# A change to a kernel

A Trainium2 kernel in raw Bass. Each change is traced through the code before it is run; then its result is given, and at the end why.

## The inputs

From the reference program:

~~~python
kernel_name = 'mk_cond_resid_d2_seqx_r4_969e3c'
~~~

The reference program's inputs, by name, type and shape:

~~~text
x: float32 [2, 1024, 256]
fside_Bx8_0: float32 [2, 8]
condB_sharedgateprob: float32 [2]
itok_B_0_2: int32 [2]
L0_cond_Wg: float32 [8, 256, 1024]
L0_cond_Wu: float32 [8, 256, 1024]
L0_cond_Wd: float32 [8, 1024, 256]
L0_cond_Sg: float32 [256, 1024]
L0_cond_Su: float32 [256, 1024]
L0_cond_Sd: float32 [1024, 256]
L1_cond_W1: float32 [256, 64]
L1_cond_b1: float32 [64]
L1_cond_v: float32 [64]
~~~

## The kernel

This version passes the check below. Parts that the changes do not touch are left out, as marked.

~~~python
import itertools
from contextlib import ExitStack
from math import prod
import concourse.bass as bass
from concourse import mybir
F32 = mybir.dt.float32
F32R = mybir.dt.float32r
I32 = mybir.dt.int32
ALU = mybir.AluOpType
ACT = mybir.ActivationFunctionType
AX_X = mybir.AxisListType.X
P = 128
# ... lines 13 to 17 left out
def cond_resid_kernel(nc, x, fside, shared_gate, prompt_type, Wg, Wu, Wd, Sg, Su, Sd, W1, b1, v, out):
    B, S, D = x.shape
# ... lines 20 to 26 left out
    PAIR = 2
# ... lines 28 to 44 left out
    NG = len(groups)
# ... lines 46 to 53 left out
    with ExitStack() as ctx:
# ... lines 55 to 137 left out
        before = sb("before", [P, P])
        after = sb("after", [P, P])
# ... lines 140 to 231 left out
        xT_copied = sem("xT_copied")
# ... lines 233 to 236 left out
        xs_split = [sem(f"xs_split{b}") for b in range(B)]
# ... lines 238 to 378 left out
        FIRST_TURN, LAST_TURN = NU + 2, NG - 1
# ... lines 380 to 388 left out
        ROUNDED = ((1, 2, 0, 4, 5, 7, 6, 3), (1, 2, 7, 6, 4, 5, 3))
        COPIED = (1, 2, 4)
# ... lines 391 to 512 left out
        def _(pool):
# ... lines 514 to 589 left out
            def parts_lo():
                pool.wait_ge(gu0_hi_done, 3)
                nc.gpsimd.tensor_tensor(w0_parts[:, 1], raw[:, 0, 3:8, 0:P], w0_parts[:, 0].bitcast(F32),
                                        ALU.subtract).then_inc(gu0_split, 1)
# ... lines 594 to 617 left out
                for m, compare in ((blk_before, ALU.is_gt), (blk_after, ALU.is_lt), (blk_same, ALU.is_equal)):
                    const(nc.gpsimd.tensor_scalar(m[:], to[:], lane[:, 0:1], None, compare))
                const(nc.gpsimd.tensor_scalar(blk_pick[:], blk_same[:], first_lane[:, 0:1], None, ALU.mult))
            def blanks():
                for side in range(NT):
                    const(nc.gpsimd.memset(v_sb[(1 - side) * A:(2 - side) * A, side:side + 1], 0.0))
                const(nc.gpsimd.iota(pos_i[:], pattern=[[P, NJ]], base=0, channel_multiplier=1))
                const(nc.gpsimd.tensor_copy(pos[:], pos_i[:]))
            def flags():
                pool.wait_ge(l1_loaded, (2 + 2 * NT) * 16)
                const(nc.gpsimd.tensor_copy(ptype[:], ptype_i[:]))
                const(nc.gpsimd.tensor_scalar(is_pre[:], ptype[:], 0.0, None, ALU.is_equal))
                const(nc.gpsimd.tensor_scalar(is_post[:], ptype[:], 1.0, None, ALU.is_equal))
                const(nc.gpsimd.tensor_scalar(w_before[:], is_post[:], -1.0, 1.0, ALU.mult, ALU.add))
                const(nc.gpsimd.tensor_scalar(w_after[:], is_pre[:], -1.0, 1.0, ALU.mult, ALU.add))
                const(nc.gpsimd.tensor_tensor(w_self[:], is_pre[:], is_post[:], ALU.add))
            def biases():
                for flag, w in ((f_before, w_before), (f_after, w_after), (f_self, w_self)):
                    const(nc.gpsimd.tensor_scalar(flag[:], w[:], 1.0, -NEG_INF, ALU.subtract, ALU.mult))
                const(nc.gpsimd.tensor_tensor(cnt_slope[:], w_before[:], w_after[:], ALU.subtract))
                const(nc.gpsimd.tensor_scalar(cnt_rest[:], w_after[:], float(S - 1), None, ALU.mult))
                const(nc.gpsimd.tensor_tensor(cnt_rest[:], cnt_rest[:], w_self[:], ALU.add))
            def mask_of(b):
                one = slice(b, b + 1)
                const(nc.gpsimd.tensor_scalar(cnt[:, b, :], pos[:], cnt_slope[:, one], cnt_rest[:, one],
                                              ALU.mult, ALU.add))
                const(nc.gpsimd.tensor_scalar(mask[:, b, :], ident[:], w_self[:, one], None, ALU.mult))
                const(nc.gpsimd.tensor_scalar(mask_part[:], before[:], w_before[:, one], None, ALU.mult))
                const(nc.gpsimd.tensor_tensor(mask[:, b, :], mask[:, b, :], mask_part[:], ALU.add))
            def mask_after(b):
                const(nc.gpsimd.tensor_scalar(mask_part[:], after[:], w_after[:, b:b + 1], None, ALU.mult))
                const(nc.gpsimd.tensor_tensor(mask[:, b, :], mask[:, b, :], mask_part[:], ALU.add))
            def block_masks(b):
                one = slice(b, b + 1)
                for m, one_way, other_way in ((blk_mask, blk_before, blk_after), (blk_mask_to, blk_after, blk_before)):
                    const(nc.gpsimd.tensor_scalar(m[:, b, :], one_way[:], w_before[:, one], None, ALU.mult))
                    const(nc.gpsimd.tensor_scalar(blk_part[:], other_way[:], w_after[:, one], None, ALU.mult))
                    const(nc.gpsimd.tensor_tensor(m[:, b, :], m[:, b, :], blk_part[:], ALU.add))
            def mask_ends(b):
                for m in (mask[:, b, :], blk_mask[:, b, :], blk_mask_to[:, b, :]):
                    const(nc.gpsimd.tensor_scalar(m, m, 1.0, -NEG_INF, ALU.subtract, ALU.mult))
            def wide_mask():
                const(nc.gpsimd.tensor_copy(ident_r[:], ident[:]))
                const(nc.gpsimd.tensor_tensor(mask_wide[:], mask[:, 1, :].unsqueeze(1).broadcast_to([P, BANK // P, P]),
                                              zero[:, 0:1].unsqueeze(2).broadcast_to([P, BANK // P, P]), ALU.add))
            def make_gates():
                pool.wait_ge(gates_loaded, 2 * 16)
                nc.gpsimd.tensor_scalar(sg_rest[:], sg[:], -1.0, 1.0, ALU.mult, ALU.add).then_inc(gate_step, 1)
                nc.gpsimd.tensor_copy(gates[:, :, E:NEXP], sg[:].unsqueeze(2)).then_inc(gate_step, 1)
                pool.wait_ge(gate_step, 2)
                nc.gpsimd.tensor_tensor(gates[:, :, 0:E], probs[:], sg_rest[:].unsqueeze(2).broadcast_to([P, B, E]),
                                        ALU.mult).then_inc(gate_step, 1)
            split_first()
            combine_pair(0)
# ... lines 672 to 679 stand in the diff
                    combine_one(5)
                elif n % PAIR == 0 and n and n + PAIR < NU:
                    combine_pair(n // PAIR + 1)
                if n < PAIR:
                    split_d(n)
                k = n // PAIR - 1
                if n % PAIR == 0:
                    if k >= 1:
                        rest_d(k)
                    if k >= 1:
                        rest_td(k - 1)
                elif k >= 0:
                    sums_d(k)
            last = NU // PAIR - 1
            rest_d(last)
            rest_td(last - 1)
            sums_d(last)
            rest_td(last)
            def rest_carry(b, n):
                half = slice(n * BANK, (n + 1) * BANK)
                pool.wait_ge(carry_exp, b * NJ + (n + 1) * BANK // P)
                nc.gpsimd.tensor_tensor(carry_low[b][:], carry[b][:, half], low_carry[:, 0:1].broadcast_to([P, BANK]),
                                        ALU.mult).then_inc(carry_masked, 1)
                pool.wait_ge(carry_masked, b * NT + n + 1)
                pool.wait_ge(carry_rounded, b * NT + n + 1)
                nc.gpsimd.tensor_tensor(carry_r[b][:, half], carry_low[b][:], carry_r[b][:, half].bitcast(F32),
                                        ALU.add).then_inc(carry_done, 1)
            def sums_h(p):
                i = NU + p * PAIR
                pool.wait_ge(h_done[1], i + 1)
                pool.wait_ge(h_done[0], i + 1)
                if p:
                    pool.wait_ge(c_split["s2"], p)
                    pool.wait_ge(sum_made["s4"], p)
                nc.gpsimd.tensor_tensor(s3[:], a_own[:], a21[p % 2][:], ALU.subtract).then_inc(sum_made["s3"], 1)
                pool.wait_ge(sum_made["s3"], p + 1)
                pool.wait_ge(h_done[1], i + 2)
                nc.gpsimd.tensor_tensor(a21[p % 2][:], a21[p % 2][:], a_own[:], ALU.add).then_inc(sum_made["s1"], 1)
                pool.wait_ge(c_split["s3"], p + 1)
                nc.gpsimd.tensor_tensor(s3[:], a_own[:], s3[:], ALU.subtract).then_inc(sum_made["s2"], 1)
                pool.wait_ge(sum_made["s2"], p + 1)
                pool.wait_ge(h_done[0], i + 2)
                pool.wait_ge(c_split["a12"], p + 1)
                nc.gpsimd.tensor_tensor(a12[:], a12[:], s3[:], ALU.subtract).then_inc(sum_made["s4"], 1)
            def join():
                joins = [0]
                def joined_to(d, t, src):
                    dst = xT[:, 1, d, t * BANK:(t + 1) * BANK]
                    joins[0] += 1
                    nc.gpsimd.tensor_tensor(dst, dst, src, ALU.add).then_inc(joined, 1)
                    pool.wait_ge(joined, joins[0])
                pool.wait_ge(emptied, LAST_TURN - FIRST_TURN)
                joined_to(1, 0, xT[:, 1, 1, BANK:2 * BANK])
                pool.wait_ge(c_split["a12"], SPS + 1)
# ... lines 734 to 747 left out
            for b in range(B):
# ... lines 749 to 751 left out
                if b == 0:
                    for p in range(SPS):
# ... lines 754 to 781 left out
                        elif p in X1_SPLIT:
# ... lines 783 to 786 left out
                            k = X1_SPLIT.index(p)
# ... lines 788 to 790 left out
            pool.wait_ge(p_done[3], NG)
# ... lines 792 to 815 left out
        def _(act):
# ... lines 817 to 821 left out
            def copy_xT(b, *blocks):
                for t, k in blocks:
                    act.wait_ge(xT_done, (b * NT + t) * KD + k + 1)
                    nc.scalar.activation(xT[:, b, k, t * BANK:(t + 1) * BANK], acc[k][t][:],
                                         ACT.Copy).then_inc(xT_copied, 1)
            def round_x(b, q):
                if (b, q) == (1, ROUNDED[1][0]):
# ... lines 829 to 836 left out
            def round_w(n):
                act.wait_ge(t_step, sums_made(n))
                if n == 2:
                    act.wait_ge(p_done[3], 1)
                if n >= WR:
                    act.wait_ge(p_done[3], n - WR + 1)
                    act.wait_ge(wq_stored[n % WR], n // WR * 16)
                s, j = n // PAIR % RAWS, n % PAIR
                part = slice(2 if n == 1 else 0, NP)
                nc.scalar.activation(weights(n)[0][:, part, :], raw[:, s, 1 + part.start:8, j * P:(j + 1) * P],
                                     ACT.Copy).then_inc(gu_hi_done, 1)
# ... lines 848 to 858 left out
            def seed(i):
                act.wait_ge(p_done[1], i + 1)
                if i >= NU + 2:
                    act.wait_ge(h_done[0], i - 1)
                elif i >= 2:
                    act.wait_ge(h_split[0], i - 1)
                elif i == 1:
                    act.wait_ge(s_done[0], SQ[6] + 1)
                nc.scalar.activation(v_ps[i % 2][:], g_ps[:], ACT.Copy).then_inc(seeded, 1)
# ... lines 868 to 872 left out
            def keep_p7(i):
                act.wait_ge(p_done[7], i + 1)
                if i > 1:
                    act.wait_ge(up1_done, i - 1)
                nc.scalar.activation(p7_sb[:], e_ps[:], ACT.Copy).then_inc(p7_copied, 1)
            def keep_v(i):
                act.wait_ge(p_done[6], i + 1)
                if i > 1:
                    act.wait_ge(gate1_done, i - 1)
                nc.scalar.activation(v_part[:], v_ps[i % 2][:], ACT.Copy).then_inc(v_copied, 1)
            def gate_second(i):
                if i == 0:
                    act.wait_ge(p_done[4], 1)
                else:
                    act.wait_ge(gate1_done, i)
                    act.wait_ge(h_done[1], i)
                nc.scalar.activation(silu1[:], gate1[:] if i else e_ps[:], ACT.Silu).then_inc(silu1_done, 1)
            def round_h(t, i):
                act.wait_ge(h_done[t], i + 1)
                if i >= HB:
                    act.wait_ge(down_done[t], i - HB + 1)
                nc.scalar.activation(h_hi[t][:, i % HB, :], h_of(t, i), ACT.Copy).then_inc(h_hi_done[t], 1)
# ... lines 895 to 954 left out
            def exp_carry(b, blocks):
                act.wait_ge(dve_l1, DVE_L1["bias", b])
                for j in blocks:
                    n, at = j * P // BANK, slice(j * P % BANK, j * P % BANK + P)
                    src = carry[b][:, j * P:(j + 1) * P]
                    if b == 0:
                        act.wait_ge(max_copied, n + 1)
                    else:
                        act.wait_ge(max_done, b * NT + n + 1)
                        src = MAXB[b][n][:, at]
                    nc.scalar.activation(carry[b][:, j * P:(j + 1) * P], src, ACT.Exp,
                                         bias=carry_bias[:, b, j:j + 1]).then_inc(carry_exp, 1)
            def round_carry(b, n):
                half = slice(n * BANK, (n + 1) * BANK)
                act.wait_ge(carry_exp, b * NJ + (n + 1) * BANK // P)
                act.wait_ge(max_done, (b + 1) * NT)
                nc.scalar.activation(carry_r[b][:, half], carry[b][:, half], ACT.Copy,
                                     scale=carry_sign[:, 0:1]).then_inc(carry_rounded, 1)
            def exp_probs(b, blocks):
                act.wait_ge(col_ready, b + 1)
                for j in blocks:
                    n, at = j * P // BANK, slice(j * P % BANK, j * P % BANK + P)
                    src = probT[b][:, j, :]
                    if b == 0:
                        act.wait_ge(dve_l1, DVE_L1[f"parg{n}", b])
                    else:
                        act.wait_ge(mask_added, n + 1)
                        src = MAXB[b][n][:, at]
                    nc.scalar.activation(probT[b][:, j, :], src, ACT.Exp,
                                         bias=score_col[:, b, j:j + 1]).then_inc(prob_done, 1)
            def first_bank(k):
                if k == 0:
                    tanh(0, 0)
                elif k == 1:
                    copy_col(0)
                elif k in (6, 7):
                    copy_max(k - 6)
            def second_bank(k):
                if k == 1:
                    copy_row(0)
            round_x(0, 1)
            round_x(0, 2)
            act.wait_ge(xT_done, KD + 1)
            nc.scalar.activation(X21[0], acc[0][1][:], ACT.Copy).then_inc(xs_hi_done[0], 1)
            act.wait_ge(xs_split[0], 1)
            copy_xT(0, BLOCK[1])
            round_x(0, 4)
            act.wait_ge(staged_g[0], 16)
            nc.scalar.activation(weights(1)[0][:, 0:2, :], raw[:, 0, 1:3, P:PAIR * P], ACT.Copy).then_inc(gu1_hi_done, 1)
            act.wait_ge(xs_split[0], 2)
            copy_xT(0, BLOCK[2])
            gate_first(0)
            round_x(0, 5)
            act.wait_ge(xs_split[0], ROUNDED[0].index(4) + 1)
# ... lines 1009 to 1047 stand in the diff
                    round_td(0)
                if i % PAIR:
                    round_td(i // PAIR)
                else:
                    round_d(i // PAIR)
            def even(i, p):
                if p:
                    round_c("s1", p - 1)
                    round_c("s2", p - 1)
                seed(i + 1)
                gate_second(i)
                first_bank(L1_STEP.get(i))
                if p:
                    round_c("s4", p - 1)
                gate_first(i + 1)
                if p == SPS:
                    round_c("s3", p)
                keep_p7(i + 1)
                round_c("a11", p)
                keep_v(i + 1)
                second_bank(L1_STEP.get(i))
            def odd(i, p):
                if p < SPS:
                    round_c("s3", p)
                if i + 1 < NG:
                    seed(i + 1)
                if p == SPS:
                    act.wait_ge(c_used["a11"], SPS)
                    nc.scalar.activation(res[:], P_BANK["a11"], ACT.Copy).then_inc(p1_kept, 1)
                gate_second(i)
                if i + 1 < NG:
                    gate_first(i + 1)
                round_c("a22", p)
                if i + 1 < NG:
                    keep_p7(i + 1)
                round_c("a12", p)
                if i + 1 < NG:
                    keep_v(i + 1)
            for p in range(SPS + 1):
                even(NU + p * PAIR, p)
                odd(NU + p * PAIR + 1, p)
            halves = [range(n * BANK // P, (n + 1) * BANK // P) for n in range(NT)]
            exp_blocks(0)
            for n in range(NT):
                exp_carry(0, halves[n])
                round_carry(0, n)
                exp_probs(0, halves[n])
            act.wait_ge(c_used["s4"], SPS)
            act.wait_ge(prob_done, NJ)
            copy_sum(0)
            tanh(1, 0)
            tanh(1, 1)
            half = slice(NJ // 2, NJ)
            nc.scalar.activation(prob_hi[:, half, :], probT[0][:, half, :], ACT.Copy).then_inc(prob_hi_done, 1)
            copy_col(1)
# ... lines 1103 to 1109 left out
            exp_probs(1, halves[0])
            round_carry(1, 1)
            exp_probs(1, halves[1])
            b, blocks = SCALED[0], PARTS[SCALED[0]][SCALED[1]]
            act.wait_ge(dve_l1, DVE_L1[f"rden{blocks.start}", b])
            act.wait_ge(pool_done, b * NJ + blocks.stop)
            for i in blocks:
                nc.scalar.activation(x2[:, b, i, :], POOLED[i % len(POOLED)][:, 0:D], ACT.Copy,
                                     scale=rden[:, b, i:i + 1]).then_inc(scaled, 1)
        @block.vector
        def _(dve):
            nc.vector.memset(blank[:].bitcast(F32), 0.0).then_inc(blank_ready, 1)
            def half_of(b, t, k):
                return xT[:, b, k, t * BANK:(t + 1) * BANK]
            def combine_x(b, q):
                a11, a12, a21, a22 = (half_of(b, t, k) for t in range(NT) for k in range(KD))
                if b:
                    dve.wait_ge(xs_split[0], len(ROUNDED[0]))
                    dve.wait_ge(x_turned, KD * NT)
                dst = sum_of(b, q)
                if q == 5:
                    ins = nc.vector.scalar_tensor_tensor(out=dst, in0=a22 if b else acc[1][1][:], scalar=-1.0, in1=a21,
                                                         op0=ALU.mult, op1=ALU.subtract)
                elif q == 7:
                    ins = nc.vector.tensor_tensor(dst, a11, a21 if b else acc[0][1][:], ALU.subtract)
                elif q == 6:
                    dve.wait_ge(s_done[b], SQ[5] + 1)
                    ins = nc.vector.scalar_tensor_tensor(out=dst, in0=sum_of(b, 5), scalar=-1.0, in1=a11,
                                                         op0=ALU.mult, op1=ALU.subtract)
                else:
                    dve.wait_ge(s_done[b], SQ[6] + 1)
                    ins = nc.vector.tensor_tensor(dst, a12, sum_of(b, 6), ALU.subtract)
                ins.then_inc(s_done[b], 1)
            def turn_x(k, t):
                half = slice(t * BANK, (t + 1) * BANK)
                dve.wait_ge(x_cut_loaded[k], P // CUT * 16)
                nc.vector.transpose(xT[:, 1, k, half], x_cut[:, k, half]).then_inc(x_turned, 1)
            def rest_x(b, q):
                dve.wait_ge(xs_hi_done[b], ROUNDED[b].index(q) + 1)
                nc.vector.tensor_tensor(xs_lo[b][:, XQ[q], :], x_source(b, q),
                                        xs_hi[b][:, XQ[q], :].bitcast(F32), ALU.subtract).then_inc(xs_split[b], 1)
            def rest_w(n):
                dve.wait_ge(gu_hi_done, n)
                hi, lo = weights(n)
                s, j = n // PAIR % RAWS, n % PAIR
                part = slice(2 if n == 1 else 0, NP)
                nc.vector.tensor_tensor(lo[:, part, :], raw[:, s, 1 + part.start:8, j * P:(j + 1) * P],
                                        hi[:, part, :].bitcast(F32), ALU.subtract).then_inc(gu_split, 1)
            rest_x(0, 1)
            rest_x(0, 2)
            dve.wait_ge(xs_hi_done[0], ROUNDED[0].index(0) + 1)
            nc.vector.tensor_copy(half_of(0, 1, 0), acc[0][1][:]).then_inc(xT_own, 1)
            nc.vector.tensor_tensor(X21[1], acc[0][1][:], X21[0].bitcast(F32), ALU.subtract).then_inc(xs_split[0], 1)
            dve.wait_ge(xs_hi_done[0], ROUNDED[0].index(4) + 1)
# ... lines 1164 to 1175 stand in the diff
            rest_w(1)
            rest_x(0, 6)
            COMBINE_X1 = {X1_AT + 2 * k: (q,) for k, q in enumerate(SQ)}
            TURN_X1 = {X1_AT - 8 + 2 * k * NT + 2 * t: (k, t) for k in range(KD) for t in range(NT)}
            REST_X1 = {X1_AT + 9 + 2 * k: (q,) for k, q in enumerate(ROUNDED[1])}
            def gate_of(i):
                b, n = groups[i][:2]
                e = uses[n][0]
                return gates[:, b, e:e + 1]
            def second_gate(i):
                dve.wait_ge(p_done[4], i + 1)
                dve.wait_ge(v_copied, i)
                if i:
                    dve.wait_ge(silu1_done, i)
                nc.vector.tensor_tensor(gate1[:], e_ps[:], v_part[:], ALU.add).then_inc(gate1_done, 1)
            def second_up(i):
                dve.wait_ge(p_done[5], i + 1)
                dve.wait_ge(p7_copied, i)
                if 1 <= i <= PAIR:
                    dve.wait_ge(h_done[1], i)
                nc.vector.tensor_tensor(up1[:], v_ps[i % 2][:], p7_sb[:], ALU.add).then_inc(up1_done, 1)
            def hidden_second(i):
                dve.wait_ge(silu1_done, i + 1)
                if i:
                    dve.wait_ge(up1_done, i)
                else:
                    dve.wait_ge(p_done[3], 1)
                if i >= NU:
                    r, p = i - NU, (i - NU) // PAIR
                    if i == NU:
                        dve.wait_ge(gu_split, NU - 1)
                        dve.wait_ge(gu0_split, 3)
                        dve.wait_ge(d_split, NU)
                        dve.wait_ge(td_split, NU // PAIR)
                    if r % PAIR == 0:
                        dst = a21[p % 2]
                        if p >= 2:
                            dve.wait_ge(c_split["s1"], p - 1)
                    else:
                        dst = a_own
                        dve.wait_ge(c_split["a11"], p + 1)
                        if p < SPS:
                            dve.wait_ge(sum_made["s3"], p + 1)
                else:
                    dst = h1
                    if i:
                        dve.wait_ge(h_split[1], i)
                    else:
                        dve.wait_ge(gate_step, 3)
                nc.vector.scalar_tensor_tensor(out=dst[:], in0=silu1[:], scalar=gate_of(i), in1=up1[:] if i else UP0_BANK[:],
                                               op0=ALU.mult, op1=ALU.mult).then_inc(h_done[1], 1)
            def hidden_first(i):
                if i == 0:
                    dve.wait_ge(gate_step, 3)
                dve.wait_ge(silu0_done, i + 1)
                dve.wait_ge(p_done[3] if i else p_done[6], i + 1)
                if i < NU:
                    dst = v_ps[i % 2][:]
                else:
                    r, p = i - NU, (i - NU) // PAIR
                    if r % PAIR == 0:
                        dst = a_own[:]
                        if p:
                            dve.wait_ge(c_split["a22"], p)
                            dve.wait_ge(sum_made["s2"], p)
                    else:
                        dst = a12[:]
                        if p:
                            dve.wait_ge(c_split["s4"], p)
                nc.vector.scalar_tensor_tensor(out=dst, in0=silu0[:, i % 2, :], scalar=gate_of(i),
                                               in1=v_ps[i % 2][:], op0=ALU.mult, op1=ALU.mult).then_inc(h_done[0], 1)
            def rest_c(q, p):
                src = {"a11": a_own, "a22": a_own, "a12": a12, "s1": a21[p % 2], "s2": s3,
                       "s3": a21[p % 2] if p == SPS else s3, "s4": a12}[q]
                hi, lo = home(q, p)
                dve.wait_ge(c_hi_done[q], p + 1)
# ... lines 1252 to 1261 left out
            def rest_h(t, i):
                dve.wait_ge(h_hi_done[t], i + 1)
                nc.vector.tensor_tensor(h_lo[t][:, i % HB, :], h_of(t, i), h_hi[t][:, i % HB, :].bitcast(F32),
                                        ALU.subtract).then_inc(h_split[t], 1)
# ... lines 1266 to 1297 left out
                step_done("before", b, nc.vector.tensor_tensor_scan(
                    row_before[b][:, 1:P], row[b][:, 0:P - 1], row[b][:, 0:P - 1], NEG_INF, ALU.max, ALU.max))
                step_done("after", b, nc.vector.tensor_tensor_scan(
                    row_after[b][:, P - 2::-1], row[b][:, P - 1:0:-1], row[b][:, P - 1:0:-1], NEG_INF,
                    ALU.max, ALU.max))
# ... lines 1303 to 1352 left out
                    mask[:, b, :].unsqueeze(1).broadcast_to([P, k, P]), ALU.add))
            def block_weights(b):
                dve.wait_ge(e_done, b + 1)
                dve.wait_ge(diag_zeroed, b + 1)
                step_done("ediag", b, nc.vector.tensor_tensor(
                    e_diag[b][:, :, 0:3 * NJ:NJ], e_blk[:, b, :].unsqueeze(2).broadcast_to([P, NJ, 3]),
                    zero[:, 0:1].unsqueeze(2).broadcast_to([P, NJ, 3]), ALU.add))
            def turn_x1(b, k, t):
                tok = slice(t * BANK, (t + 1) * BANK)
                dve.wait_ge(acc_read[t], KD * (b + 1))
                nc.vector.transpose(x1_cut[b][:, k, :, t * NJ // NT:(t + 1) * NJ // NT, :].rearrange("p c j d -> p j c d"),
                                    xT[:, b, k, tok].rearrange("p (j c d) -> p j c d", c=P // CUT, d=CUT)
                                    ).then_inc(x1_turned[b], 1)
            def rest_sum(b):
                dve.wait_ge(sum_rounded, b + 1)
                nc.vector.scalar_tensor_tensor(out=blk_sum[:, b, :], in0=SUM[b], scalar=low_sum[:, 0:1],
                                               in1=blk_sum[:, b, :].bitcast(F32), op0=ALU.mult,
                                               op1=ALU.add).then_inc(sum_copied, 1)
            def finish(b, *parts):
                for k in parts:
                    blocks = PARTS[b][k]
                    j, n = blocks.start, b * NJ + blocks.start
                    some, at = slice(j, blocks.stop), slice(j % HEAD, j % HEAD + len(blocks))
                    pair = POOLED_PAIR[n // HEAD % len(POOLED_PAIR)]
                    dve.wait_ge(pool_done, b * NJ + blocks.stop)
                    step_done(f"den{j}", b, nc.vector.tensor_tensor(den[:, b, some], pair[:, at, D], cnt[:, b, some],
                                                                    ALU.mult))
                    after_step(f"den{j}", b)
                    step_done(f"rden{j}", b, nc.vector.reciprocal(rden[:, b, some], den[:, b, some]))
                    if (b, k) == SCALED:
                        continue
                    after_step(f"rden{j}", b)
                    for i in blocks:
                        nc.vector.scalar_tensor_tensor(out=x2[:, b, i, :], in0=pair[:, i % HEAD, 0:D],
                                                       scalar=rden[:, b, i:i + 1], in1=x1[b][:, i, 0:D],
                                                       op0=ALU.mult, op1=ALU.add).then_inc(out_done, 1)
            def second_layer(k):
                if k == 1:
                    dve.wait_ge(const_step, CONST_STEPS)
                    block_maxima(0)
                elif k == 2:
                    maxima_beside(0)
                elif k == 3:
                    carry_biases(0)
                    max_joins(0)
                elif k == 4:
                    negative_maxima(0)
                    negative_parts(0)
                elif k in (5, 6):
                    spread_out(0, k - 5)
            def second_layer_bank(k):
                if k == 3:
                    carried_maxima(0)
                    block_args(0)
                elif k in (6, 7):
# ... lines 1408 to 1420 stand in the diff
            rest_h(0, 1)
            hidden_second(1)
            second_up(2)
            second_gate(2)
            for i in range(PAIR, NU):
                if i == PAIR:
                    rest_h(1, 1)
                else:
                    second_gate(i)
                    second_up(i)
                hidden_second(i)
                if i - 1 in round_at:
                    rest_w(round_at[i - 1])
                hidden_first(i)
                rest_h(1, i)
                rest_h(0, i)
                if i in TURN_X1:
                    turn_x(*TURN_X1[i])
                for q in COMBINE_X1.get(i, ()):
                    combine_x(1, q)
                for q in REST_X1.get(i, ()):
                    rest_x(1, q)
            def even(i, p):
                second_gate(i)
                if i == ADD_AT:
                    add_acc(1)
                empty(i - 1)
                second_up(i)
                hidden_second(i)
                second_layer_bank(L1_STEP.get(i))
                if p == 0:
                    c12, c22 = into("s4", 1), into("s1", 1)
                    nc.vector.tensor_tensor(c12, c12, c22, ALU.subtract).then_inc(x_less, 1)
                else:
                    rest_c("s1", p - 1)
                    rest_c("s2", p - 1)
                hidden_first(i)
                if p:
                    rest_c("s4", p - 1)
                if p == SPS:
                    rest_c("s3", p)
                rest_c("a11", p)
                second_layer(L1_STEP.get(i))
            def odd(i, p):
                second_gate(i)
                empty(i - 1)
                second_up(i)
                hidden_second(i)
                if p == 0:
                    add_acc(0)
                rest_c("s3", p)
                hidden_first(i)
                rest_c("a22", p)
                rest_c("a12", p)
                if i in TURN_X1_0:
                    turn_x1(0, *TURN_X1_0[i])
            def last_odd(i, p):
                second_gate(i)
                second_up(i)
                hidden_second(i)
# ... lines 1481 to 1501 left out
            even(NG - PAIR, SPS)
            last_odd(NG - 1, SPS)
# ... lines 1504 to 1520 left out
        def _(pe):
# ... lines 1522 to 1537 left out
            def product(q, i, ps, start):
                b = groups[i][0]
                if i == first_of_b[b]:
                    pe.wait_ge(xs_split[b], XQ[q] + 1)
                elif i == 1:
                    pe.wait_ge(xs_split[0], ROUNDED[0].index(q) + 1)
# ... lines 1544 to 1546 left out
            def first_group(first_half):
# ... lines 1548 to 1555 left out
                for ps, w, t, signals in steps:
                    for k in range(KD):
                        if ps is g_ps:
                            pe.wait_ge(gu0_split, 1)
                            pe.wait_ge(xs_split[0], k + 1)
                        elif ps is v_ps[0]:
                            pe.wait_ge(gu0_split, 2)
                        elif ps is e_ps and k == 0:
                            pe.wait_ge(xs_split[0], ROUNDED[0].index(0) + 1)
                        elif ps is e_ps:
                            pe.wait_ge(xs_split[0], ROUNDED[0].index(4) + 1)
                        else:
                            pe.wait_ge(xT_copied, COPIED.index(4) + 1)
# ... lines 1569 to 1583 left out
            def gate_end(i):
                pe.wait_ge(seeded, i)
                product(2, i, g_ps, False)
            def p7(i):
                if i == 1:
                    pe.wait_ge(gu_split, i)
                    pe.wait_ge(silu1_done, 1)
                else:
                    pe.wait_ge(gate1_done, i - 1)
                if i - 1 in bank_users:
                    pe.wait_ge(*bank_users[i - 1][0])
                product(7, i, e_ps, True)
            def p6(i):
                product(6, i, v_ps[i % 2], False)
# ... lines 1598 to 1603 left out
            def p3(i):
                pe.wait_ge(up1_done, i)
                product(3, i, v_ps[i % 2], False)
            def down(t, i):
                b, n, first, end = groups[i]
                pe.wait_ge(d_split, n + 1)
                if first and b == 0:
                    pe.wait_ge(xs_split[0], len(ROUNDED[0]))
                    pe.wait_ge(xT_own, 1)
                    pe.wait_ge(xT_copied, len(BLOCK))
# ... lines 1614 to 1636 left out
            def last_down(f, t):
                k, q = SP0 + SPS, (("a11", "s3"), ("a12", "a22"))[f][t]
                if f == 0 and t == 0:
                    pe.wait_ge(wd_fetched[k % DR], (SPS // DR + 1) * 16)
                    pe.wait_ge(silu0_done, NG)
                    pe.wait_ge(h_done[0], NG - 1)
                elif f == 0:
                    pe.wait_ge(res_step, 1)
                    pe.wait_ge(gate1_done, NG - 1)
# ... lines 1646 to 1730 left out
            def bank_free(n):
# ... lines 1732 to 1737 left out
                elif n >= len(POOLED):
                    if n - len(POOLED) in BY_ACT:
                        pe.wait_ge(scaled, BY_ACT.index(n - len(POOLED)) + 1)
# ... lines 1741 to 1766 left out
                    n = b * NJ + j
                    if first:
                        bank_free(n)
                    pe.wait_ge(carry_done, b * NT + j * P // BANK + 1)
                    mm = nc.tensor.matmul(POOLED[n % len(POOLED)][:, 0:XA], carry_r[b][:, j * P:(j + 1) * P],
                                          blk_sum[:, b, :], start=first, stop=not first, skip_group_check=True)
                    if not first:
                        mm.then_inc(pool_done, 1)
            bank_users = {0: ((tanh_done, 1), None),
                          1: ((col_ready, 1), (row_copied, 2)),
                          3: ((dve_l1, DVE_L1["earg", 0]), None),
                          6: ((dve_l1, DVE_L1["parg0", 0]), None),
                          7: ((dve_l1, DVE_L1["parg1", 0]), None)}
            bank_users = {i: bank_users[k] for i, k in L1_STEP.items() if k in bank_users}
            def first_bank(k):
                if k not in (None, 2, 4, 5):
                    pe.wait_ge(gate1_done, L1_AT + L1_EVERY * k)
                if k == 0:
                    attn(0, 0)
                elif k == 1:
                    score_cols(0, 0)
                elif k == 3:
                    spread_blocks(0)
                elif k in (6, 7):
                    spread_maxima(0, k - 6)
            def second_bank(k):
                if k == 1:
                    pe.wait_ge(silu0_done, L1_AT + L1_EVERY * k + 2)
                    score_rows(0)
            pe.wait_ge(blank_ready, 1)
            keep_busy(7, *v_ps)
            pe.wait_ge(ident_ready, 1)
            transpose_x(0)
            keep_busy(2, *v_ps)
            transpose_x(1)
            first_group(True)
            gate_start(1)
            first_group(False)
            gate_end(1)
            p7(1)
            p6(1)
            for i in range(1, NG):
                if i == L1_AT:
                    pe.wait_ge(const_step, CONST_STEPS)
                p4(i)
                if i + 1 < NG:
                    gate_start(i + 1)
                p5(i)
                first_bank(L1_STEP.get(i))
                if i >= NU + LAG:
                    p = (i - NU) // PAIR - 1
                    if i % PAIR == 0:
                        own_sum("a11", p)
                        own_sum("s3", p)
                    else:
# ... lines 1822 to 1835 stand in the diff
                    last_down(0, 0)
                if i >= NU + LAG:
                    turn_sum(i)
                elif i >= LAG:
                    down(1, i - LAG)
            last_down(0, 1)
            last_down(1, 0)
            last_down(1, 1)
            block_sums(0)
            attn(1, 0)
            attn(1, 1)
            score_cols(1, 0)
            score_cols(1, 1)
            pool_probs(0, range(1))
            pool_carries(0, range(1))
            score_rows(1)
            pool_probs(0, range(1, 2))
            pool_carries(0, range(1, 2))
            transpose_x1(1, 0)
            spread_blocks(1)
            transpose_x1(1, 1, 2, 3)
            pick_maxima()
            pool_probs(0, range(2, 4))
            pool_carries(0, range(2, 4))
            block_sums(1)
            add_mask(0)
            for j in range(4, NJ, HEAD):
                pool_probs(0, range(j, j + HEAD))
                pool_carries(0, range(j, j + HEAD))
            add_mask(1)
            for j in range(0, NJ, 2 * HEAD):
                pool_carries(1, range(j, j + HEAD), first=True)
                pool_probs(1, range(j, j + HEAD), first=False)
                pool_probs(1, range(j + HEAD, j + 2 * HEAD))
                pool_carries(1, range(j + HEAD, j + 2 * HEAD))
_INS = ["x", "fside_Bx8_0", "condB_sharedgateprob", "itok_B_0_2", "L0_cond_Wg", "L0_cond_Wu", "L0_cond_Wd",
        "L0_cond_Sg", "L0_cond_Su", "L0_cond_Sd", "L1_cond_W1", "L1_cond_b1", "L1_cond_v"]
def kernel(**inputs):
    import numpy as np
    import concourse.bacc as bacc
    from concourse.bass_utils import run_bass_kernel_spmd
    nc = bacc.Bacc("TRN2", target_bir_lowering=False, num_devices=1)
    arrays, args = {}, []
    for name in _INS:
        a = np.ascontiguousarray(inputs[name])
        arrays[f"in_{name}"] = a
        args.append(nc.dram_tensor(f"in_{name}", a.shape, mybir.dt.from_np(a.dtype), kind="ExternalInput").ap())
    args.append(nc.dram_tensor("out_x", inputs["x"].shape, F32, kind="ExternalOutput").ap())
    cond_resid_kernel(nc, *args)
    return run_bass_kernel_spmd(nc, [arrays], core_ids=[0]).results[0]["out_x"]
~~~

## The check

Each version is built for the chip and then run in the instruction-level simulator with its race detector on. The run must end, and the outputs must be finite and agree with the reference within bounds. A version can fail by a data race, a semaphore race, a deadlock, NaN or inf, wrong values, a read of memory that it has not written, or a refusal by the build. The simulator fills memory that was never written with NaN and refuses most reads of bytes that still belong to an earlier tile. The race detector takes semaphore waits and drains, with what follows from them, as order. Queue order serves between TensorE's matmuls and transposes, except in the row-tile case below; on another engine it does not order a compute instruction's write after an earlier compute instruction's read, whatever the distance. It also counts as data races, when nothing orders them, two engines on one PSUM bank and 32-partition quadrant, reads included; two matmuls from different row tiles of one tiling mode into one bank and quadrant; and two Pool instructions in which different Q7 cores both read or both write the same 16 partitions, the cores being counted from each operand's start partition. A wait on an engine's compute instruction covers its earlier compute instructions. Most reads of SBUF or PSUM bytes last written under another tensor's name are refused, padding included.

## Change 1, to the kernel above

~~~diff
--- before.py
+++ after.py
@@ -672,8 +672,8 @@
             combine_one(2)
             make_gates()
             parts_hi()
+            parts_lo()
             combine_one(3)
-            parts_lo()
             for n in range(NU):
                 if n == PAIR:
                     combine_one(4)
@@ -1009,39 +1009,48 @@
             copy_xT(0, BLOCK[4])
             round_x(0, 7)
             round_w(1)
+            gate_second(0)
             seed(1)
             round_x(0, 6)
-            gate_second(0)
             round_w(2)
             keep_p7(1)
             gate_first(1)
             round_h(0, 0)
             keep_v(1)
+            seed(2)
             round_x(0, 3)
-            seed(2)
             round_w(3)
-            gate_second(1)
             keep_p7(2)
             gate_first(2)
             round_h(1, 0)
             keep_v(2)
             round_h(0, 1)
+            gate_second(1)
             seed(3)
             round_h(1, 1)
+            gate_second(2)
+            round_w(4)
             ROUND_X1 = {X1_AT + 8 + 2 * k: (q,) for k, q in enumerate(ROUNDED[1])}
             for i in range(PAIR, NU):
-                if i > PAIR:
+                if i > 2 * PAIR:
                     seed(i + 1)
-                gate_second(i)
-                if i == PAIR:
-                    round_w(4)
+                    gate_second(i)
                 gate_first(i + 1)
-                round_h(1, i)
-                keep_p7(i + 1)
-                round_h(0, i)
-                keep_v(i + 1)
+                if i < 2 * PAIR:
+                    keep_p7(i + 1)
+                    round_h(1, i)
+                    keep_v(i + 1)
+                    round_h(0, i)
+                else:
+                    round_h(1, i)
+                    keep_p7(i + 1)
+                    round_h(0, i)
+                    keep_v(i + 1)
                 if i in round_at:
                     round_w(round_at[i])
+                if i < 2 * PAIR:
+                    seed(i + 2)
+                    gate_second(i + 1)
                 for q in ROUND_X1.get(i, ()):
                     round_x(1, q)
                 if i == PAIR:
@@ -1164,12 +1173,12 @@
             dve.wait_ge(xT_own, 1)
             combine_x(0, 5)
             rest_x(0, 4)
+            dve.wait_ge(xT_copied, COPIED.index(1) + 1)
+            dve.wait_ge(xs_split[0], ROUNDED[0].index(0) + 1)
+            combine_x(0, 7)
             dve.wait_ge(gu1_hi_done, 1)
             nc.vector.tensor_tensor(weights(1)[1][:, 0:2, :], raw[:, 0, 1:3, P:PAIR * P],
                                     weights(1)[0][:, 0:2, :].bitcast(F32), ALU.subtract).then_inc(gu1_split, 1)
-            dve.wait_ge(xT_copied, COPIED.index(1) + 1)
-            dve.wait_ge(xs_split[0], ROUNDED[0].index(0) + 1)
-            combine_x(0, 7)
             rest_x(0, 5)
             combine_x(0, 6)
             rest_x(0, 7)
@@ -1408,13 +1417,13 @@
                     prob_args(0, k - 6)
             hidden_first(0)
             rest_w(2)
+            rest_h(0, 0)
+            second_gate(1)
             dve.wait_ge(xT_copied, COPIED.index(2) + 1)
             combine_x(0, 3)
-            rest_h(0, 0)
-            second_gate(1)
-            hidden_second(0)
             second_up(1)
             rest_x(0, 3)
+            hidden_second(0)
             rest_w(3)
             hidden_first(1)
             rest_h(1, 0)
@@ -1822,14 +1831,17 @@
                         own_sum("s2", p)
                 elif i >= LAG:
                     down(0, i - LAG)
-                if i + 1 < NG:
+                if i == 1:
+                    p7(i + 1)
                     gate_end(i + 1)
-                if i > 1:
+                    p6(i + 1)
                     p3(i)
-                if i + 1 < NG:
+                elif i + 1 < NG:
+                    gate_end(i + 1)
+                    p3(i)
                     p7(i + 1)
                     p6(i + 1)
-                if i == 1:
+                else:
                     p3(i)
                 second_bank(L1_STEP.get(i))
                 if i == NG - 1:
~~~

### Trace

1. The hunks, in order.
- Pool: `parts_lo()` now precedes `combine_one(3)`. Touches w0_parts, raw slot 0, gu0_hi_done, gu0_split.
- ScalarE start: `gate_second(0)` moves before `seed(1)`, `seed(2)` before `round_x(0, 3)`, `gate_second(1)` after `round_h(0, 1)`. `gate_second(2)` and `round_w(4)` come before the loop. Touches v_ps, e_ps, gate1, silu1, seeded, silu1_done, gu_hi_done.
- ScalarE loop: for i = 2, 3 keep_p7 and keep_v interleave differently with round_h, and `seed(i + 2)`, `gate_second(i + 1)` are issued a turn early.
- VectorE start: `combine_x(0, 7)` moves before the gu1_split subtract. Touches xT, s_done, gu1_split.
- VectorE later: `rest_h(0, 0)` and `second_gate(1)` precede `combine_x(0, 3)`, and `hidden_second(0)` drops behind `second_up(1)` and `rest_x(0, 3)`. Touches up1, h1, h_done[1], up1_done, gate1.
- TensorE: for i = 1 the order becomes p7(2), gate_end(2), p6(2), p3(1). For later i it is gate_end, p3, p7, p6 as before.

2. Pool hunk. `parts_lo` waits `pool.wait_ge(gu0_hi_done, 3)`, then writes w0_parts[:, 1] from raw[:, 0, 3:8, 0:P] and increments gu0_split. Could the third gu0_hi_done increment need `combine_one(3)`? The incrementing lines and the body of combine_one are left out, so this cannot be closed from print. A reader of this increment, `dve.wait_ge(gu0_split, 3)` in `hidden_second`, would only be served earlier. Nothing printed shows a fault.

3. ScalarE, trip 0. `gate_second(0)` waits p_done[4] >= 1 and reads e_ps. `seed(1)` waits p_done[1] >= 2 and s_done[0] >= SQ[6]+1. Does PE need seeded before it can give p_done[4]? PE issues first_group(True), gate_start(1), first_group(False), then gate_end(1) with `pe.wait_ge(seeded, i)`. The e_ps steps of group 0 are inside first_group, so both come before gate_end(1). Their xs_split wait for operand 4 is served by `rest_x(0, 4)`, early on VectorE. Is e_ps then overwritten under the silu? p7(1) waits `pe.wait_ge(silu1_done, 1)`, which covers it.

4. VectorE, `combine_x(0, 7)` moved up. Its waits are xT_copied >= COPIED.index(1)+1 = 1 and xs_split[0] >= ROUNDED[0].index(0)+1 = 3. ScalarE issues copy_xT(0, BLOCK[1]) after `act.wait_ge(xs_split[0], 1)`. The third xs_split increment is the X21[1] subtract, earlier on VectorE. Both can be met without the gu1_split subtract. The s_done[0] order stays 5, 7, 6, 3.

5. VectorE, the block around `hidden_second(0)`. The new queue order is: hidden_first(0), rest_w(2), rest_h(0, 0), second_gate(1), wait xT_copied >= COPIED.index(2)+1 = 2, combine_x(0, 3), second_up(1), rest_x(0, 3), hidden_second(0), rest_w(3), hidden_first(1).
- rest_h(0, 0) needs h_hi_done[0] >= 1, from round_h(0, 0) on ScalarE, which needs h_done[0] >= 1 from hidden_first(0). That is served.
- second_gate(1) needs p_done[4] >= 2, v_copied >= 1 and silu1_done >= 1. v_copied comes from keep_v(1), whose printed wait is p_done[6] >= 2. p6(1) precedes the PE loop and p4(1) is early in its first trip. silu1_done = 1 comes from step 3. On the printed lines these are served.
- combine_x(0, 3) needs s_done[0] >= SQ[6]+1, from combine_x(0, 6) before it.

6. Now second_up(1). Its body is:
`dve.wait_ge(p_done[5], i + 1)`, threshold 2;
`dve.wait_ge(p7_copied, i)`, threshold 1;
`if 1 <= i <= PAIR: dve.wait_ge(h_done[1], i)`. PAIR = 2 and i = 1, so VectorE waits for h_done[1] >= 1.
Who raises h_done[1]? The printed increment is the last line of `hidden_second`, `.then_inc(h_done[1], 1)`, a VectorE instruction. Before the change, hidden_second(0) stood directly ahead of second_up(1), so the value was 1 at this wait. After it, hidden_second(0) stands two calls later in the same VectorE stream.

7. Could another instruction bring h_done[1] to 1? hidden_first raises h_done[0] only. ScalarE and Pool, in round_h, gate_second and sums_h, only wait on h_done[1]. The diff removes the one hidden_second(0) call and adds it back after second_up(1), so no earlier copy is visible; hidden_second(1) is later still. Waits on VectorE's own stream block everything behind them, because the wait is an instruction in program order. The value stays 0 while 1 is required. The cycle is second_up(1) → h_done[1] → hidden_second(0), queued behind second_up(1). It holds on every schedule.

8. What the other engines do then. PE at i = 1 runs p7(2), whose `pe.wait_ge(gate1_done, 1)` is met by second_gate(1). gate_end(2) needs seeded >= 2: seed(2) waits p_done[1] >= 3 from gate_start(2) and h_split[0] >= 1 from rest_h(0, 0), both served. p6(2) follows. p3(1) then waits `pe.wait_ge(up1_done, i)` = 1, which second_up(1) never gives. ScalarE, if not held sooner, stops in keep_p7(2) at up1_done >= 1. No engine can free VectorE.

9. Is there a race before the stall? seed(2) overwrites v_ps[0] after hidden_first(0) wrote it and rest_h(0, 0) read it in place. The h_split[0] >= 1 wait orders the write, and round_h(0, 0) precedes it through h_hi_done. keep_v(2) overwrites v_part behind gate1_done >= 1. PE's p7(2) overwrites e_ps behind the same count, after second_gate(1) read it. These three hand-offs are ordered.

10. Later ScalarE hunks, briefly. For i = 2, `seed(i + 2)` = seed(4) waits h_split[0] >= 3, given by rest_h(0, 2), and `gate_second(3)` waits gate1_done >= 3 and h_done[1] >= 3. Both lie beyond the stall and are never reached, so they cannot be the first failure.

11. Weighing. The certain fault is the VectorE self-wait: second_up(1) requires h_done[1] >= 1 while its producer is queued behind it. Left-out lines leave only combine_one and the gu0_hi_done producers open, and neither removes this wait. The forecast is a deadlock in the opening groups, with PE at p3(1) as a follower.

Verdict before the run: it deadlocks (chance of passing: 2 in 100).

### Result

The version deadlocked.

~~~text
DeadlockException: Deadlock detected!
simulate(): machine quiescent with 8 timeline(s) still parked — deadlock:
  Core 0: DVE waits for an instruction of its own.
  Core 0: DVE is stuck at I-6342 (TensorTensor, kernel.py:1205): h_done1 (Sem173) is 0 and must be >= 1. DVE I-6348 (TensorScalarPtr, kernel.py:1234) would add 1, but comes 3 instructions after this wait, on the same engine; 143 more instructions would add to it.
  Core 0: SP is stuck at I-237 (DMACopy, kernel.py:411): gu_split (Sem152) is 2 and must be >= 3. DVE I-6350 (TensorTensor, kernel.py:1165) would add 1, but comes 4 instructions after I-6342, where DVE is stuck; 68 more instructions would add to it.
  Core 0: PE is stuck at I-9890 (EventSemaphore, just before kernel.py:1544): up1_done (Sem170) is 0 and must be >= 1. DVE I-6342 (TensorTensor, kernel.py:1205) would add 1, but DVE is stuck at it; 142 more instructions would add to it.
  Core 0: ACT is stuck at I-2373 (Activation, kernel.py:877): up1_done (Sem170) is 0 and must be >= 1. DVE I-6342 (TensorTensor, kernel.py:1205) would add 1, but DVE is stuck at it; 142 more instructions would add to it.
  Core 0: PL is stuck at I-988 (EventSemaphore, just before kernel.py:537): staged_g1 (Sem126) is 16 and must be >= 32. SP I-237 (DMACopy, kernel.py:411) would add 16, but SP is stuck at it; 16 more instructions would add to it.
~~~

## Trying a fix

Step 6 found this. DVE is stuck at I-6342, the add of `second_up(1)`, with h_done1 at 0 against 1; its first producer is I-6348, `hidden_second(0)`, 3 instructions later. The PE and ACT waits on up1_done follow, as do SP on gu_split and Pool on staged_g1.

~~~diff
--- before.py
+++ after.py
@@ -1422,7 +1422,7 @@
             dve.wait_ge(xT_copied, COPIED.index(2) + 1)
             combine_x(0, 3)
+            hidden_second(0)
             second_up(1)
             rest_x(0, 3)
-            hidden_second(0)
             rest_w(3)
             hidden_first(1)
~~~

`hidden_second(0)` needs silu1_done, p_done[3] and gate_step, all produced without `second_up(1)`, so h_done[1] reaches 1 before the wait. `combine_x(0, 3)` keeps its new place, and `second_up(1)` still orders the read of `UP0_BANK` before up1_done. The risk is a second fault in the early `seed(i + 2)` and `gate_second(i + 1)` turns, which the stall hid. Their printed counts close; left-out waits on weights and banks stay open. Chance of passing: 83 in 100.

The patched version passed the check.

The pass confirms that `hidden_second(0)` ahead of `second_up(1)` ends the stall; the patched version was not run on a chip. It cures the fault and adds no wait. It gives up the delay of `hidden_second(0)` behind `second_up(1)` and `rest_x(0, 3)`. Another place is `if 1 <= i <= PAIR:` for i = 1, dependent on left-out uses of `UP0_BANK`. No hunk was tested alone.

## Why change 1 failed

A wait holds everything behind it on its engine, as the code and the message show. The Trainium skill's PSUM page and hang guide fit this: VectorE's queue is strict FIFO, and unsatisfiable waits are a cause of hangs, so a chip would hang too (not run). Before the change, `hidden_second(0)` stood directly ahead of `second_up(1)`.

The trace in hindsight. The forecast of a deadlock was right, and steps 6 and 7 decided it. The message also confirms step 8's followers, PE in `p3(1)` and ACT in `keep_p7(2)`.

Step 11 is false in "leave only combine_one and the gu0_hi_done producers open": the bodies of `gate_start` and `p4` and the definition of `h_of` are left out too, and steps 5, 8 and 9 rest on them. The stall itself settles that the waits ahead of it on VectorE were met.

Step 2's doubt about moving `parts_lo()` is settled by the patched version, which keeps that move and passes. Step 10 rightly put the later ScalarE hunks beyond the stall; they too are kept and pass in the patched version.

To carry over. When a call is moved past another on the same engine, list every wait inside the calls it passes, with index conditions evaluated for the actual trip, and check that none needs the moved call's increment. Then ask which buffer such a wait protects on that trip.
